# A change to a kernel

A Trainium2 kernel in raw Bass. Each change is traced through the code before it is run; then its result is given, and at the end why.

## The inputs

From the reference program:

~~~python
kernel_name = 'mk_hybrid_d1_jaxref_r8_f1da94'
~~~

The reference program's inputs, by name, type and shape:

~~~text
L0_attn_a_x: float32 [4, 512, 128]
L0_attn_a_qkv_w: float32 [128, 384]
L0_attn_a_qkv_b: float32 [384]
L0_attn_a_qn_scale: float32 [8]
L0_attn_a_qn_bias: float32 [8]
L0_attn_a_kn_scale: float32 [8]
L0_attn_a_kn_bias: float32 [8]
L0_attn_a_ttt_gate: float32 [128, 512]
L0_attn_a_ttt_val: float32 [128, 512]
L0_attn_a_ttt_proj: float32 [512, 128]
L0_attn_a_proj_w: float32 [128, 128]
L0_attn_a_proj_b: float32 [128]
L0_attn_b_g: float32 [1, 1, 128]
L0_attn_b_b: float32 [1, 1, 128]
L0_attn_b_w_qkv: float32 [128, 3072]
L0_attn_b_w_out: float32 [1024, 128]
L0_attn_b_b_out: float32 [128]
L0_ffn_We: float32 [8, 128, 128]
L0_ffn_be: float32 [8, 128]
L0_ffn_Wg: float32 [128, 8]
L0_ffn_bg: float32 [8]
~~~

## The kernel

This version passes the check below. Parts that the changes do not touch are left out, as marked.

~~~python
from contextlib import ExitStack
import concourse.bass as bass
from concourse import mybir
F32 = mybir.dt.float32
F32R = mybir.dt.float32r
BF16 = mybir.dt.bfloat16
ALU = mybir.AluOpType
ACT = mybir.ActivationFunctionType
AX = mybir.AxisListType
P = 128
BATCH, SEQ = 4, 512
TOK = BATCH * SEQ
NT = TOK // P
TPB = SEQ // P
QH, QD = 16, 8
HID = 4 * P
NC = HID // P
# ... lines 18 to 21 left out
HEADS, DH = 16, 64
NP = HEADS // 2
FRAME = 32
NE = 8
LN_EPS = 1e-5
NEG = -1e30
class Tile:
    def __init__(self, i, j, base=0):
        self.i, self.j, self.base = i, j, base
        self.ring = j % 2
    def done(self, n=1, k=1):
        return self.i * (2 * k) + (self.j * k + n + self.base * k)
    def cols(self, width=P):
        return bass.ds(self.i * (2 * width) + self.j * width, width)
    def number(self):
        return 2 * self.i + self.j if isinstance(self.i, int) else None
# ... lines 38 to 41 left out
def pipeline(e, *stages, count=NT):
    last = max(lag for lag, _ in stages)
    start = last + last % 2
    def turn(i, j, base):
        for lag, step in stages:
            if i is not None or 0 <= j - lag < count:
                step(Tile(0 if i is None else i, j - lag, base))
    def run(base=0):
        for s in range(start):
            turn(None, s, base)
        if start < count:
            with e.Fori(start // 2, count // 2) as i:
                for j in range(2):
                    turn(i, j, base)
        for s in range(max(start, count), count + last):
            turn(None, s, base)
    return run
class Chain:
    def __init__(self, e, sem, start=0):
        self.e, self.sem, self.n = e, sem, start
    def __call__(self, ins):
        ins.then_inc(self.sem, 1)
        self.n += 1
        self.e.wait_ge(self.sem, self.n)
        return self.n
def mm3(e, out, ah, al, bh, bl, start=True, stop=True):
    e.matmul(out, ah, bh, start=start, stop=False)
    e.matmul(out, ah, bl, start=False, stop=False)
    return e.matmul(out, al, bh, start=False, stop=stop)
class Kernel:
    def __init__(self, nc, ctx, args, out):
        self.nc, self.ctx = nc, ctx
        self.a, self.out = args, out
        sb, ps = self.sb, self.ps
        self.x = sb("x", [P, NT, P])
        self.ident = sb("ident", [P, P])
        self.ones = sb("ones", [P, P])
        self.mean = sb("mean", [P, NT])
        self.rstd = sb("rstd", [P, NT])
        self.stats = sb("stats", [P, NT, 6])
# ... lines 82 to 88 stand in the diff
        self.lng, self.lnb = sb("lng", [P, 1]), sb("lnb", [P, 1])
        self.s_late, self.s_bias, self.s_parts = self.sem("late"), self.sem("bias"), self.sem("parts")
        self.gradient_sems()
        self.schulz_sems()
    def first_attention_tensors(self, ctx):
        sb = lambda name, shape, dt=F32: ctx.enter_context(self.nc.sbuf_tensor(name, shape, dt))
        self.qkv = sb("qkv", [P, NT, 3 * P])
        self.qkT = sb("qkT", [P, 2, TOK])
        self.ssq = sb("ssq", [P, NT * 2 * QH])
        self.gv = sb("gv", [P, 2 * HID])
        self.gvh, self.gvl = sb("gvh", [P, 2 * HID], F32R), sb("gvl", [P, 2 * HID], F32R)
        self.proj, self.projT = sb("proj", [P, NC, P]), sb("projT", [P, HID])
        self.pTh, self.pTl = sb("pTh", [P, HID], F32R), sb("pTl", [P, HID], F32R)
        self.zeros = sb("zeros", [P, HID], BF16)
        self.be = sb("be", [P, NT, P])
        self.pw, self.pb = sb("proj_w", [P, P]), sb("proj_b", [P, 1, P])
        self.wqkv = sb("wqkv", [P, 3 * HEADS * DH])
    def sb(self, name, shape, dt=F32):
        return self.ctx.enter_context(self.nc.sbuf_tensor(name, shape, dt))
    def ps(self, name, shape, dt=F32):
        return self.ctx.enter_context(self.nc.psum_tensor(name, shape, dt))
    def sem(self, name):
        return self.ctx.enter_context(self.nc.semaphore(name))
    def take_stats(self, e, tile):
        return e.bn_stats(self.stats[:, bass.ds(tile, 1), :], self.x[:, bass.ds(tile, 1), :])
    def ln_vector(self, e, s_var, s_root, s_ln):
        st, w = self.stats, self.lnw
        c = Chain(e, s_ln)
        c(e.tensor_tensor(w[:, 0, :], st[:, :, 1], st[:, :, 4], ALU.subtract))
        c(e.tensor_tensor(w[:, 1, :], w[:, 0, :], w[:, 0, :], ALU.mult))
        c(e.tensor_tensor(w[:, 2, :], st[:, :, 2], st[:, :, 5], ALU.add))
        c(e.scalar_tensor_tensor(w[:, 3, :], w[:, 1, :], P / 4.0, w[:, 2, :], ALU.mult, ALU.add))
        c(e.tensor_scalar(w[:, 3, :], w[:, 3, :], 1.0 / P, LN_EPS, ALU.mult, ALU.add))
        e.sem_inc(s_var, 1)
        c(e.tensor_tensor(w[:, 0, :], st[:, :, 1], st[:, :, 4], ALU.add))
        c(e.tensor_scalar(self.mean[:, :], w[:, 0, :], 0.5, None, ALU.mult))
        e.wait_ge(s_root, 1)
        c(e.reciprocal(self.rstd[:, :], w[:, 1, :]))
        return c.n
    def ln_scalar(self, e, s_var, s_root):
        e.preload_act_table(ACT.Sqrt)
        e.wait_ge(s_var, 1)
        e.activation(self.lnw[:, 1, :], self.lnw[:, 3, :], ACT.Sqrt).then_inc(s_root, 1)
    def qkv_phase(self):
        nc, sem = self.nc, self.sem
        x, qkv, qkT, ident, ssq = self.x, self.qkv, self.qkT, self.ident, self.ssq
        s_x = [sem(f"p_x{g}") for g in range(BATCH)]
        s_w, s_unit, s_fast, s_cst = sem("p_w"), sem("p_unit"), sem("p_fast"), sem("p_cst")
        s_stat, s_var, s_root, s_ln, s_shift = (sem("p_" + n) for n in ("stat", "var", "root", "ln", "shift"))
        s_xn, s_xT, s_xTs, s_qkv, s_out, s_sq, s_ss, s_rt, s_gd, s_inv, s_m, s_s, s_b, s_T, s_e, s_k = (
            sem("p_" + n) for n in "xn xT xTs qkv out sq ss rt gd inv m s b T e k".split())
        s_pt, s_ptc, s_pre = sem("p_pt"), sem("p_ptc"), sem("p_pre")
        with ExitStack() as c:
            sb = lambda n, s, d=F32: c.enter_context(nc.sbuf_tensor("p_" + n + "_", s, d))
            ps = lambda n, s, d=F32: c.enter_context(nc.psum_tensor("p_" + n + "_", s, d))
            w, bias = sb("w", [P, 3 * P]), sb("bias", [P, 3 * P])
            scale, shift_ = sb("scale", [P, 2, QD]), sb("shift", [P, 2, QD])
            scale_all, shift_all = sb("scale_all", [P, 2 * P]), sb("shift_all", [P, 2 * P])
            xn, xTs = sb("xn", [P, 2, P]), sb("xTs", [P, 2, P])
# ... lines 148 to 152 left out
            psT = [ps(f"T{r}", [P, 2, P]) for r in range(2)]
            psP = ps("P", [P, NC, P])
            block = c.enter_context(nc.Block())
            xsrc = self.a["L0_attn_a_x"].rearrange("b (t p) d -> p (b t) d", p=P)
            row = lambda name: self.a[name].rearrange("(a n) -> a n", a=1)
# ... lines 158 to 172 left out
            def _(pool):
# ... lines 174 to 186 left out
                wide = lambda ap: ap.rearrange("p (a d) -> p a d", d=P)
# ... lines 188 to 206 left out
            def _(act):
# ... lines 208 to 213 left out
                def norm(t):
                    act.wait_ge(s_xT, t.done())
                    act.activation(xn[:, t.ring, :], x[:, tile(t), :].rearrange("p a d -> p (a d)"), ACT.Identity,
                                   bias=nmr[:, tile(t)], scale=self.rstd[:, tile(t)]).then_inc(s_xn, 1)
                def copy(t):
                    act.wait_ge(s_xT, t.done() + 2)
                    act.activation(xTs[:, t.ring, :], psX[t.ring][:, :], ACT.Copy).then_inc(s_xTs, 1)
# ... lines 221 to 227 left out
                def take(t):
                    act.wait_ge(s_T, t.done() + 2)
                    act.activation(qkT[:, :, t.cols()], psT[t.ring][:, :, :], ACT.Copy).then_inc(s_e, 1)
                def keep(t):
                    act.wait_ge(s_b, t.done() + 2)
                    act.activation(qkv[:, tile(t), P:2 * P], u[:, t.ring, P:2 * P], ACT.Copy).then_inc(s_k, 1)
# ... lines 234 to 251 left out
                def turn(t):
                    pe.wait_ge(s_b, t.done() + 2)
                    pe.wait_ge(s_e, t.done())
                    pe.transpose(psT[t.ring][:, 0, :], u[:, t.ring, 0:P], ident[:, :])
                    pe.transpose(psT[t.ring][:, 1, :], u[:, t.ring, P:2 * P], ident[:, :]).then_inc(s_T, 1)
# ... lines 257 to 294 left out
    def gradient_phase(self, step):
        nc, qkv, qkT, g = self.nc, self.qkv, self.qkT, self.g
        base = step * NT
        with ExitStack() as c:
# ... lines 299 to 317 left out
                    pool.sem_inc(g["sp"], 2)
# ... lines 319 to 326 left out
                    pool.tensor_tensor(sp_[:, t.ring, :], s_[:, t.ring, :], t1[:, t.ring, :], ALU.subtract).then_inc(g["sp"], 1)
# ... lines 328 to 358 left out
            def _(pe):
# ... lines 360 to 387 left out
                def turn_d(t):
                    pe.wait_ge(g["d"], t.done())
                    pe.transpose(dTp, d[:, t.ring, :], self.ident[:, :]).then_inc(g["DT"], 1)
                def back(t):
# ... lines 392 to 394 left out
                    mm3(pe, psD[:, :], dTh[:, t.ring, :], dTl[:, t.ring, :], self.pTh[:, :], self.pTl[:, :]).then_inc(g["DH"], 1)
                def add(n, src, ready):
# ... lines 397 to 410 left out
            def _(dve):
                if step == 0:
                    for n in ("sw", "dTl", "dg"):
                        dve.sem_inc(g[n], 1)
                    dve.sem_inc(g["du"], 2)
                def swish(t):
                    dve.wait_ge(g["sig"], t.done())
                    dve.wait_ge(g["du"], t.done())
                    dve.tensor_tensor(sw[:, t.ring, :], psG[:, :], s_[:, t.ring, :], ALU.mult).then_inc(g["sw"], 1)
                def hidden(t):
# ... lines 421 to 423 left out
                    dve.tensor_tensor(h[:, t.ring, :], sw[:, t.ring, :], u_[:, t.ring, :], ALU.mult).then_inc(g["h"], 1)
                def fall(t):
                    dve.scalar_tensor_tensor(t1[:, t.ring, :], s_[:, t.ring, :], 1.0, sw[:, t.ring, :],
                                             ALU.subtract, ALU.mult).then_inc(g["t1"], 1)
                def error(t):
                    dve.wait_ge(g["PR"], t.done())
                    dve.tensor_tensor(d[:, t.ring, :], pred, qkv[:, bass.ds(t.i * 2 + t.j, 1), 2 * P:3 * P],
                                      ALU.subtract).then_inc(g["d"], 1)
                def dT_low(t):
                    dve.wait_ge(g["dTh"], t.done())
                    dve.tensor_tensor(dTl[:, t.ring, :], dTp, dTh[:, t.ring, :].bitcast(F32), ALU.subtract).then_inc(g["dTl"], 1)
                def grad_val(t):
                    dve.wait_ge(g["DH"], t.done())
                    dve.tensor_tensor(du[:, t.ring, :], psD[:, :], sw[:, t.ring, :], ALU.mult).then_inc(g["du"], 1)
                def grad_gate(t):
                    dve.wait_ge(g["w1"], t.done() + 2)
                    dve.tensor_tensor(dg[:, t.ring, :], psD[:, :], w1[:, t.ring, :], ALU.mult).then_inc(g["dg"], 1)
                pipeline(dve, (1, swish), (2, error), (1, hidden), (2, dT_low), (1, fall), (2, grad_val), (2, grad_gate))(base)
    USED = ("xt", "x", "scaled", "p0", "t0", "a1", "p1", "q1", "xt2", "x2", "a2",
            "p2", "t2", "a3", "p3", "t3", "a4", "p4", "q4", "new", "newT")
    LATE_LOADS = 10 + NT
    def load_later_weights(self, sp):
        row = lambda name: self.a[name].rearrange("(a n) -> a n", a=1)
        loads = [
            (self.we[:, :].rearrange("d (e o) -> d e o", e=NE), self.a["L0_ffn_We"].rearrange("e d o -> d e o")),
# ... lines 449 to 455 stand in the diff
            (self.pw[:, :], self.a["L0_attn_a_proj_w"]),
            (self.pb[:, 0, :], row("L0_attn_a_proj_b").broadcast_to([P, P])),
        ]
        for dst, src in loads:
            sp.dma_start(dst, src).then_inc(self.s_late, 16)
        sp.wait_ge(self.s_bias, 1)
        for t in range(NT):
            sp.dma_start(self.be[t * NE:(t + 1) * NE, t, :], self.a["L0_ffn_be"]).then_inc(self.s_late, 16)
    def part_later_weights(self, pool):
        wide = lambda ap: ap.rearrange("p (a d) -> p a d", d=P)
        times = lambda ap, n=NE: ap[:, :].unsqueeze(1).broadcast_to([P, n, P])
        v = slice(2 * HEADS * DH, 3 * HEADS * DH)
        pool.wait_ge(self.s_late, 16 * self.LATE_LOADS)
        c = Chain(pool, self.s_parts)
        for src, high, low in ((self.we[:, :], self.weh[:, :], self.wel[:, :]),
# ... lines 471 to 476 stand in the diff
        self.parts_done = c.n
    def part_attention_weights(self, pool):
        wide = lambda ap: ap.rearrange("p (a d) -> p a d", d=P)
        qk = slice(0, 2 * HEADS * DH)
        c = Chain(pool, self.s_parts, self.parts_done)
        c(pool.tensor_tensor(wide(self.wh[:, qk]), wide(self.wqkv[:, qk]),
                             self.ones[:, :].unsqueeze(1).broadcast_to([P, 2 * NE, P]), ALU.mult))
        c(pool.tensor_tensor(self.wl[:, qk], self.wqkv[:, qk], self.wh[:, qk].bitcast(F32), ALU.subtract))
    def schulz_sems(self):
        self.used = [self.sem(f"ns_used{m}") for m in range(3)]
        self.made = [self.sem(f"ns_made{m}") for m in range(3)]
        self.s_trace, self.s_norm, self.s_root, self.s_rate, self.s_nsv = (
            self.sem("ns_" + n) for n in ("trace", "norm", "root", "rate", "v"))
        self.s_gh, self.s_ph, self.s_lo = self.sem("ns_gh"), self.sem("ns_ph"), self.sem("ns_lo")
    def schulz_phase(self, step):
        nc, acc, ident = self.nc, self.acc, self.ident
        used, made = self.used, self.made
        def after(m, name):
            names = self.USED[:len(self.USED) - (m < 2)]
            return step * len(names) + names.index(name) + 1
        def result(m, name):
            names = [n for n in self.USED[:len(self.USED) - (m < 2)] if n not in ("xt", "scaled")]
            return step * len(names) + names.index(name) + 1
        with ExitStack() as c:
            sb = lambda n, s, d=F32: c.enter_context(nc.sbuf_tensor(f"n{step}_{n}", s, d))
            XT, X, XT2, X2 = (sb(n, [P, 3, NC, P]) for n in ("XT", "X", "XT2", "X2"))
            A, T1, T, Q = (sb(n, [P, 3, P]) for n in ("A", "T1", "T", "Q"))
            Pm = sb("P", [P, 2, 3, P])
# ... lines 505 to 511 left out
            def _(pool):
                if step == TTT_STEPS - 1:
                    self.part_later_weights(pool)
                for m in range(2):
                    half = slice(m * HID, (m + 1) * HID)
                    pool.wait_ge(self.s_gh, 2 * step + m + 1)
                    pool.tensor_tensor(self.gvl[:, half], self.gv[:, half], self.gvh[:, half].bitcast(F32),
                                       ALU.subtract).then_inc(self.s_lo, 1)
            @block.tensor
            def _(pe):
# ... lines 522 to 525 left out
                def square(k):
                    for m in range(3):
                        pe.wait_ge(used[m], after(m, f"a{k}" if k else "scaled"))
                        pe.matmul(small[m][:, 1, :], A[:, m, :], A[:, m, :], start=True, stop=True).then_inc(made[m], 1)
                def times_a(k, with_q=False):
                    for m in range(3):
# ... lines 532 to 534 left out
                        pe.matmul(small[m][:, 2, :], Pm[:, k % 2, m, :], A[:, m, :], start=True, stop=True).then_inc(made[m], 1)
# ... lines 536 to 583 left out
            def _(act):
                def copy(m, dst, src, name):
                    if name != "xt":
                        act.wait_ge(made[m], result(m, name))
                    act.activation(dst, src, ACT.Copy).then_inc(used[m], 1)
# ... lines 589 to 609 left out
                for m in range(2):
                    act.wait_ge(used[m], after(m, "new"))
                    half = slice(m * HID, (m + 1) * HID)
# ... lines 613 to 673 left out
    def query_phase(self):
        nc, sem, x, qkT = self.nc, self.sem, self.x, self.qkT
        names = "pw pwc qh ql gu sig sw h o xb x".split()
        q = {n: sem("q_" + n) for n in names}
        with ExitStack() as c:
            sb = lambda n, s, d=F32: c.enter_context(nc.sbuf_tensor("q_" + n + "_", s, d))
            ps = lambda n, s, d=F32: c.enter_context(nc.psum_tensor("q_" + n + "_", s, d))
# ... lines 681 to 686 left out
            rows = lambda b: x[:, b.cols(TPB), :]
            chunked = lambda lag, step: [(lag, lambda b, n=n: step(b, n)) for n in range(NC)]
            @block.gpsimd
            def _(pool):
                def add_bias(b):
                    pool.tensor_tensor(rows(b), rows(b), self.pb[:, :, :].broadcast_to([P, TPB, P]), ALU.add).then_inc(q["xb"], 1)
# ... lines 693 to 695 left out
            def _(act):
                act.preload_act_table(ACT.Sigmoid)
                act.sem_inc(q["gu"], 2 * NC)
                def high(b):
                    act.wait_ge(q["gu"], b.done(0, NC) + NC)
                    act.activation(qh[:, b.ring, :], qkT[:, 0, b.cols(SEQ)], ACT.Copy).then_inc(q["qh"], 1)
# ... lines 702 to 705 left out
                def fold(b):
                    if b.number() == 0:
                        act.wait_ge(q["pw"], 1)
                        act.activation(pw[:, :, :], psW[:, :, :], ACT.Copy).then_inc(q["pwc"], 1)
                pipeline(act, (0, high), (0, fold), *chunked(1, sigmoid), count=BATCH)()
            @block.tensor
            def _(pe):
# ... lines 713 to 715 left out
                def gate_up(b, n):
# ... lines 717 to 719 left out
                    for half, ps_ in ((0, psG), (1, psU)):
                        cols = slice(half * HID + n * P, half * HID + n * P + P)
# ... lines 722 to 737 left out
            def _(dve):
                dve.sem_inc(q["sw"], 2)
                dve.sem_inc(q["h"], 2)
                dve.sem_inc(q["x"], 1)
                def low(b):
                    dve.wait_ge(q["qh"], b.done())
                    dve.tensor_tensor(ql[:, b.ring, :], qkT[:, 0, b.cols(SEQ)], qh[:, b.ring, :].bitcast(F32),
                                      ALU.subtract).then_inc(q["ql"], 1)
                def swish(b, n):
                    dve.wait_ge(q["sig"], b.done(n + 1, NC))
                    dve.wait_ge(q["h"], b.done(n + 1, NC))
                    dve.tensor_tensor(sw[:, n % 2, :], psG[:, n % 2, :], sg[:, n % 2, :], ALU.mult).then_inc(q["sw"], 1)
                def hidden(b, n):
                    dve.wait_ge(q["sw"], b.done(n + 1, NC) + 2)
                    if n == 0 and b.number() not in (0, 1):
                        dve.wait_ge(q["o"], b.done(NC, NC) - 2 * NC)
                    dve.tensor_tensor(hT[:, b.ring, n, :], psU[:, n % 2, :], sw[:, n % 2, :], ALU.mult).then_inc(q["h"], 1)
                def add(b):
                    dve.wait_ge(q["o"], b.done(NC, NC))
                    dve.wait_ge(q["xb"], b.done())
                    dve.tensor_tensor(rows(b), rows(b), psO[:, :, :], ALU.add).then_inc(q["x"], 1)
                def stats(b):
                    dve.wait_ge(q["x"], b.done() + 1)
                    for n in range(TPB):
                        self.take_stats(dve, b.i * (2 * TPB) + b.j * TPB + n)
                stages = []
                for a, b in zip(chunked(1, swish), chunked(1, hidden)):
                    stages += [a, b]
                pipeline(dve, (0, low), *stages, (2, add), (2, stats), count=BATCH)()
    def moe_phase(self, nth):
        nc, x, ident = self.nc, self.x, self.ident
        own = []
        def sem(n):
# ... lines 771 to 805 stand in the diff
            def _(pool):
# ... lines 807 to 990 stand in the diff
    PAIRS = BATCH * NP
    GROUPS = ((3,), (2,), (1, 0))
    NG = len(GROUPS)
    FIRST_BLOCK = {3: 0, 2: 4, 1: 7, 0: 9}
    BLOCKS = 10
    class Group:
        def __init__(self, n):
            self.n = n
            self.pair, self.g = divmod(n, Kernel.NG)
            self.b, self.p = divmod(self.pair, NP)
            self.par = self.pair % 2
            self.tiles = Kernel.GROUPS[self.g]
            self.blocks = slice(Kernel.FIRST_BLOCK[self.tiles[0]] * P,
                                (Kernel.FIRST_BLOCK[self.tiles[-1]] + self.tiles[-1] + 1) * P)
# ... lines 1005 to 1007 left out
        def heads(self):
            for h in range(2):
                for r, qt in enumerate(self.tiles):
                    first = Kernel.FIRST_BLOCK[qt] * P
                    yield h, qt, slice(first, first + (qt + 1) * P), (0, 2, 4)[self.g] + h * len(self.tiles) + r
    def attention_phase(self):
        nc, x, ident = self.nc, self.x, self.ident
        names = ("var root ln cst xn xb xT xa xh xl pq pk pv po qe ke ve oe S mx ex rs ns TA TB eA eB PV oT res").split()
        t = {n: self.sem("t_" + n) for n in names}
        Group = self.Group
        with ExitStack() as c:
            sb = lambda n, s, d=F32: c.enter_context(nc.sbuf_tensor("t_" + n + "_", s, d))
            ps = lambda n, s, d=F32: c.enter_context(nc.psum_tensor("t_" + n + "_", s, d))
            wh, wl, wout, bout, lng, lnb = self.wh, self.wl, self.wout, self.bout, self.lng, self.lnb
            mask = sb("mask", [P, SEQ])
            xn, xT = sb("xn", [P, TPB, P]), sb("xT", [P, SEQ])
            xh, xl = sb("xh", [P, 2, SEQ], F32R), sb("xl", [P, 2, SEQ], F32R)
# ... lines 1025 to 1030 left out
            psS, psT, psO, psP = ps("S", [P, 3, 512]), ps("T", [P, 2, 512]), ps("O", [P, 512]), ps("P", [P, 2, 512])
            block = c.enter_context(nc.Block())
            flat = lambda ap: ap.rearrange("p a d -> p (a d)")
            LT, LV = 3, 4
            N = self.PAIRS * self.NG
            STEPS = N + LV
            def at(n, lag):
# ... lines 1038 to 1050 left out
            for pair in range(self.PAIRS):
                if pair + 1 < self.PAIRS:
                    uses += [("q", pair + 1), ("k", pair + 1)]
                if values(pair):
                    b, half, n = values(pair)
# ... lines 1056 to 1064 left out
            def bank(kind, n):
# ... lines 1066 to 1072 left out
            def _(pool):
# ... lines 1074 to 1077 left out
                def add_bias(b):
                    pool.wait_ge(t["xn"], b + 1)
                    rows = x[:, b * TPB:(b + 1) * TPB, :]
                    pool.tensor_tensor(rows, rows, bout[:, :, :].broadcast_to([P, TPB, P]), ALU.add).then_inc(t["xb"], 1)
# ... lines 1082 to 1095 left out
            def _(act):
# ... lines 1097 to 1106 left out
                def exps(G):
                    for k, (h, qt, cols, n) in enumerate(G.heads()):
                        act.wait_ge(t["mx"], G.op0 + k + 1)
                        act.activation(pr[:, G.par, h, cols], pr[:, G.par, h, cols], ACT.Exp, bias=nmin[:, G.par, n:n + 1],
                                       scale=-1.0, accum_out=rsum[:, G.par, n:n + 1]).then_inc(t["ex"], 1)
# ... lines 1112 to 1116 left out
                for s in range(STEPS):
                    G, T = at(s, 0), at(s, LT)
# ... lines 1119 to 1127 left out
            def _(pe):
# ... lines 1129 to 1134 left out
                def project(pair, kind, first, done):
                    b, p = divmod(pair, NP)
                    cols = slice(first + p * P, first + p * P + P)
# ... lines 1138 to 1164 left out
                def turn(G):
                    for h, done, free in ((0, t["TA"], t["eA"]), (1, t["TB"], t["eB"])):
                        pe.wait_ge(t["ns"], 2 * G.n + h + 1)
                        if G.n:
                            pe.wait_ge(free, G.n)
                        for k in range(0, G.width, P):
                            at_ = G.blocks.start + k
                            last = pe.transpose(psT[:, h, k:k + P], pr[:, G.par, h, at_:at_ + P], ident[:, :])
                        last.then_inc(done, 1)
                def weigh(G):
                    pe.wait_ge(t["eA"], G.n + 1)
                    pe.wait_ge(t["eB"], G.n + 1)
                    if G.g == 0:
                        pe.wait_ge(t["ve"], G.b * 8 + (G.p // TPB) * TPB + TPB)
                        if G.pair:
                            pe.wait_ge(t["oT"], G.pair)
                    for qt in G.tiles:
                        for n in range(qt + 1):
                            for h in range(2):
                                d = slice(h * DH, h * DH + DH)
                                at_ = (self.FIRST_BLOCK[qt] + n) * P
                                last = pe.matmul(psO[d, qt * P:qt * P + P], v[:, G.b % 2, n, G.p * P + h * DH:G.p * P + h * DH + DH],
                                                 pT[:, G.par, h, at_:at_ + P], start=(n == 0), stop=(n == qt))
                    if G.g == 2:
                        last.then_inc(t["PV"], 1)
# ... lines 1190 to 1202 left out
                for s in range(STEPS):
                    G, T, O = at(s, 0), at(s, LT), at(s, LV)
# ... lines 1205 to 1225 left out
            def _(dve):
# ... lines 1227 to 1237 left out
                    dve.tensor_tensor(xl[:, b % 2, :], xT[:, :], xh[:, b % 2, :].bitcast(F32), ALU.subtract).then_inc(t["xl"], 1)
# ... lines 1239 to 1270 left out
                def stats(r):
                    dve.wait_ge(t["res"], r + 1)
                    self.take_stats(dve, r)
# ... lines 1274 to 1279 left out
                for s in range(STEPS):
                    G, R, T, O = at(s, 0), at(s, 1), at(s, LT), at(s, LV + 1)
# ... lines 1282 to 1319 left out
                k.acc = sums.enter_context(nc.psum_tensor("acc", [P, 3, NC, P], F32))
# ... lines 1321 to 1349 left out
~~~

## The check

Each version is built for the chip and then run in the instruction-level simulator with its race detector on. The run must end, and the outputs must be finite and agree with the reference within bounds. A version can fail by a data race, a semaphore race, a deadlock, NaN or inf, wrong values, a read of memory that it has not written, or a refusal by the build. The simulator fills memory that was never written with NaN and refuses most reads of bytes that still belong to an earlier tile.

## Change 1, to the kernel above

~~~diff
--- before.py
+++ after.py
@@ -82,7 +82,8 @@
         self.lnw = sb("lnw", [P, 4, NT])
         self.we = sb("we", [P, NE * P])
         self.weh, self.wel = sb("weh", [P, NE * P], F32R), sb("wel", [P, NE * P], F32R)
-        self.wg, self.bg = sb("wg", [P, NE]), sb("bg", [NE, 1])
+        self.wg, self.bg = sb("wg", [P, NE]), sb("bg", [P, 1, NE])
+        self.wgh, self.wgl = sb("wgh", [P, NE], F32R), sb("wgl", [P, NE], F32R)
         self.beh, self.bel = sb("beh", [P, NT * P], F32R), sb("bel", [P, NT * P], F32R)
         self.wh, self.wl = sb("wh", [P, 3 * HEADS * DH], F32R), sb("wl", [P, 3 * HEADS * DH], F32R)
         self.wout, self.bout = sb("wout", [P, NP, P]), sb("bout", [P, 1, P])
@@ -449,7 +450,7 @@
             (self.wqkv[:, :], self.a["L0_attn_b_w_qkv"]),
             (self.wout[:, :, :], self.a["L0_attn_b_w_out"].rearrange("(n p) d -> p n d", p=P)),
             (self.wg[:, :], self.a["L0_ffn_Wg"]),
-            (self.bg[:, :], self.a["L0_ffn_bg"].rearrange("(n a) -> n a", a=1)),
+            (self.bg[:, 0, :], row("L0_ffn_bg").broadcast_to([P, NE])),
             (self.bout[:, 0, :], row("L0_attn_b_b_out").broadcast_to([P, P])),
             (self.lng[:, :], self.a["L0_attn_b_g"].rearrange("a b d -> d (a b)")),
             (self.lnb[:, :], self.a["L0_attn_b_b"].rearrange("a b d -> d (a b)")),
@@ -471,6 +472,8 @@
                                (self.wqkv[:, v], self.wh[:, v], self.wl[:, v])):
             c(pool.tensor_tensor(wide(high), wide(src), times(self.ones), ALU.mult))
             c(pool.tensor_tensor(low, src, high.bitcast(F32), ALU.subtract))
+        c(pool.tensor_tensor(self.wgh[:, :], self.wg[:, :], self.ones[:, 0:NE], ALU.mult))
+        c(pool.tensor_tensor(self.wgl[:, :], self.wg[:, :], self.wgh[:, :].bitcast(F32), ALU.subtract))
         be = self.be[:, :, :].rearrange("p t d -> p (t d)")
         c(pool.tensor_tensor(wide(self.beh[:, :]), self.be[:, :, :], times(self.ones, NT), ALU.mult))
         c(pool.tensor_tensor(self.bel[:, :], be, self.beh[:, :].bitcast(F32), ALU.subtract))
@@ -771,35 +774,43 @@
             own.append(nc.alloc_semaphore(f"m{nth}_{n}"))
             return own[-1]
         s_var, s_root, s_ln = sem("var"), sem("root"), sem("ln")
-        s_xn, s_xT, s_xTs, s_keep, s_L, s_l = (sem(n) for n in ("xn", "xT", "xTs", "keep", "L", "l"))
-        s_sh, s_e, s_c, s_wT, s_wTs, s_B, s_xb = (sem(n) for n in ("sh", "e", "c", "wT", "wTs", "B", "xb"))
-        s_hi, s_lo, s_E, s_y, s_z, s_z2, s_z3, s_x, s_out = (sem(n) for n in ("hi", "lo", "E", "y", "z", "z2", "z3", "x", "out"))
-        s_prio, s_w, s_lT, s_lTs = sem("prio"), sem("w"), sem("lT"), sem("lTs")
-        ACT_E = 4
+        s_xn, s_xT, s_xh, s_xl, s_L, s_lg, s_sh, s_e, s_c = (sem(n) for n in "xn xT xh xl L lg sh e c".split())
+        s_prio, s_wT, s_wh, s_wl, s_B, s_xb = (sem(n) for n in "prio wT wh wl B xb".split())
+        s_E, s_y, s_a, s_z, s_x, s_out = (sem(n) for n in "E y a z x out".split())
+        ON_DVE = 5
         with ExitStack() as c:
             sb = lambda n, s, d=F32: c.enter_context(nc.sbuf_tensor(f"m{nth}_{n}_", s, d))
             ps = lambda n, s, d=F32: c.enter_context(nc.psum_tensor(f"m{nth}_{n}_", s, d))
-            weh, wel, wg, bg, beh, bel = self.weh, self.wel, self.wg, self.bg, self.beh, self.bel
-            xn, xTs, xnT = sb("xn", [P, 2, TPB, P]), sb("xTs", [P, 2, SEQ]), sb("xnT", [P, TOK])
+            weh, wel, beh, bel, wgh, wgl = self.weh, self.wel, self.beh, self.bel, self.wgh, self.wgl
+            xn = sb("xn", [P, 2, TPB, P])
+            xh, xl = sb("xh", [P, TOK], F32R), sb("xl", [P, TOK], F32R)
             prio, logit, gate, gate2, eq, sel, sel2, wt = (sb(n, [P, NT, NE]) for n in
                                                            ("prio", "logit", "gate", "gate2", "eq", "sel", "sel2", "wt"))
             m1, m2, pm, tot, rtot = (sb(n, [P, NT]) for n in ("m1", "m2", "pm", "tot", "rtot"))
-            lTs = sb("lTs", [NE, 2, SEQ])
             wTh, wTl = sb("wTh", [P, P], F32R), sb("wTl", [P, P], F32R)
-            xh, xl = sb("xh", [P, 2, P], F32R), sb("xl", [P, 2, P], F32R)
-            y, z, z2, z3 = sb("y", [P, 2, NE * P]), sb("z", [P, 2, 4 * P]), sb("z2", [P, 2, 2 * P]), sb("z3", [P, 2, P])
-            psT, psL = ps("T", [P, 2, 512]), ps("L", [P, 2, 512])
-            psE = ps("E", [P, 2, NE * P])
+            y, z = sb("y", [P, 4, (NE - ON_DVE) * P]), sb("z", [P, 4, P])
+            a, b = sb("a", [P, 4, P]), sb("b", [P, 4, P])
+            psAll = ps("A", [P, 8, 512])
+            psT, psL = psAll[:, 0:2, :], psAll[:, 2:4, :]
             block = c.enter_context(nc.Block())
-            tile = lambda t: bass.ds(t.i * 2 + t.j, 1)
-            FIRST = [Tile(0, j) for j in range(2)]
-            later = lambda step: lambda t: None if t.number() in (0, 1) else step(t)
+            banks = (psT[:, 1, :], psL[:, 0, :], psL[:, 1, :], psT[:, 0, :])
+            block_of = lambda g: slice(g * SEQ, g * SEQ + SEQ)
+            tile_of = lambda t: slice(t * P, t * P + P)
+            weight = lambda t, e: wt[:, t, e:e + 1]
+            def experts_of(t, first, count=1):
+                at = (4, 6, 0, 2)[t % 4] + first * P // 512
+                return psAll[:, at, first * P % 512:first * P % 512 + count * P]
+            def sums(t, k):
+                if t == 0 and k % 2 == 0:
+                    return k // 2 + 1
+                turn = t + k % 2
+                return 3 + 5 * (turn - 1) + ((k // 2 + 1) if turn == NT else k + 1)
             @block.sync
             def _(sp):
                 if nth == 1:
                     dst = self.out.rearrange("b (t p) d -> p (b t) d", p=P)
                     for g in range(BATCH):
-                        sp.wait_ge(s_x, (g + 1) * TPB + 2)
+                        sp.wait_ge(s_x, (g + 1) * TPB)
                         sp.dma_start(dst[:, g * TPB:(g + 1) * TPB, :], x[:, g * TPB:(g + 1) * TPB, :]).then_inc(s_out, 16)
                     sp.wait_ge(s_out, 16 * BATCH)
             @block.gpsimd
@@ -807,184 +818,155 @@
                 for n in range(NE):
                     last = pool.memset(prio[:, :, n:n + 1], float(NE - n))
                 last.then_inc(s_prio, 1)
-                pool.sem_inc(s_keep, 2)
-                def keep(g):
-                    pool.wait_ge(s_xTs, g.done())
-                    split = lambda ap: ap.rearrange("p (t d) -> p t d", d=P)
-                    pool.tensor_tensor(split(xnT[:, g.cols(SEQ)]), split(xTs[:, g.ring, :]),
-                                       self.ones[:, :].unsqueeze(1).broadcast_to([P, TPB, P]), ALU.mult).then_inc(s_keep, 1)
-                pipeline(pool, (0, keep), count=BATCH)()
-                def add_half(t):
-                    pool.wait_ge(s_y, t.done() + 2)
-                    pool.wait_ge(s_w, t.done() + 2)
-                    pool.wait_ge(s_z2, t.done())
-                    pool.tensor_tensor(z[:, t.ring, :], y[:, t.ring, 0:4 * P], y[:, t.ring, 4 * P:8 * P], ALU.add).then_inc(s_z, 1)
-                def low(t):
-                    pool.wait_ge(s_hi, t.done())
-                    pool.tensor_tensor(xl[:, t.ring, :], xnT[:, t.cols()], xh[:, t.ring, :].bitcast(F32), ALU.subtract).then_inc(s_lo, 1)
-                pool.sem_inc(s_z, 2)
-                pipeline(pool, (0, low), (2, add_half))()
+                def close(t):
+                    pool.wait_ge(s_a, max(sums(t, ON_DVE - 1), sums(t, ON_DVE - 2)))
+                    pool.tensor_tensor(x[:, t, :], a[:, t % 4, :], b[:, t % 4, :], ALU.add).then_inc(s_x, 1)
+                for t in range(NT):
+                    r = t % 4
+                    if t > 1:
+                        close(t - 2)
+                    pool.wait_ge(s_y, t + 1)
+                    if t > 3:
+                        pool.wait_ge(s_a, sums(t - 4, 1))
+                    pool.tensor_tensor(z[:, r, :], y[:, r, 0:P], y[:, r, P:2 * P], ALU.add).then_inc(s_z, 1)
+                    pool.wait_ge(s_z, 2 * t + 1)
+                    pool.tensor_tensor(z[:, r, :], z[:, r, :], y[:, r, 2 * P:3 * P], ALU.add).then_inc(s_z, 1)
+                close(NT - 2)
+                close(NT - 1)
             @block.scalar
             def _(act):
                 self.ln_scalar(act, s_var, s_root)
-                def copy(t):
-                    act.wait_ge(s_xT, t.done() + 2)
-                    act.wait_ge(s_keep, t.done())
-                    act.wait_ge(s_lT, t.done())
-                    act.activation(xTs[:, t.ring, :], psT[:, t.ring, :], ACT.Copy).then_inc(s_xTs, 1)
-                def take_logits(g):
-                    act.wait_ge(s_lT, g.done() + 2)
-                    act.wait_ge(s_L, g.done())
-                    act.activation(lTs[:, g.ring, :], psL[0:NE, g.ring, :], ACT.Identity, bias=bg[:, :]).then_inc(s_lTs, 1)
-                act.sem_inc(s_lT, 2)
-                act.sem_inc(s_L, 2)
-                act.sem_inc(s_lTs, 2)
-                pipeline(act, (0, copy), (1, take_logits), count=BATCH)()
-                def high(t):
-                    act.wait_ge(s_E, t.done())
-                    act.activation(xh[:, t.ring, :], xnT[:, t.cols()], ACT.Copy).then_inc(s_hi, 1)
-                act.sem_inc(s_E, 2)
-                act.sem_inc(s_w, 2)
+                for g in range(BATCH):
+                    act.wait_ge(s_xT, g + 1)
+                    act.activation(xh[:, block_of(g)], psT[:, g % 2, :], ACT.Copy).then_inc(s_xh, 1)
                 act.preload_act_table(ACT.Exp)
-                act.wait_ge(s_keep, 1 + 2)
-                for t in FIRST:
-                    high(t)
                 act.wait_ge(s_sh, 1)
                 act.activation(gate[:, :, :], logit[:, :, :], ACT.Exp).then_inc(s_e, 1)
-                act.wait_ge(s_keep, BATCH + 2)
-                def weights_high(t):
-                    if t.number() == 0:
-                        act.wait_ge(s_wT, 1)
-                        act.activation(wTh[:, :], psT[:, 0, 0:P], ACT.Copy).then_inc(s_wTs, 1)
-                def weigh_last(t):
-                    act.wait_ge(s_E, t.done() + 2)
-                    act.wait_ge(s_z, t.done())
-                    for n in range(NE - ACT_E, NE):
-                        cols = slice(n * P, n * P + P)
-                        last = act.activation(y[:, t.ring, cols], psE[:, t.ring, cols], ACT.Copy,
-                                              scale=wt[:, tile(t), n:n + 1].rearrange("p a e -> p (a e)"))
-                    last.then_inc(s_w, 1)
-                pipeline(act, (0, later(high)), (1, weights_high), (2, weigh_last))()
+                act.wait_ge(s_wT, 1)
+                act.activation(wTh[:, :], psT[:, 0, 0:P], ACT.Copy).then_inc(s_wh, 1)
+                for t in range(NT):
+                    act.wait_ge(s_E, t + 1)
+                    if t > 3:
+                        act.wait_ge(s_z, 2 * t - 6)
+                    for k in range(NE - ON_DVE):
+                        e = ON_DVE + k
+                        last = act.activation(y[:, t % 4, tile_of(k)], experts_of(t, e), ACT.Copy, scale=weight(t, e))
+                    last.then_inc(s_y, 1)
             @block.tensor
             def _(pe):
-                def turn(t):
-                    pe.wait_ge(s_xn, t.done())
-                    if t.number() not in (0, 1):
-                        pe.wait_ge(s_xTs, t.done(-1))
+                def turn(g):
+                    pe.wait_ge(s_xn, g + 1)
+                    if g > 1:
+                        pe.wait_ge(s_xl, g - 1)
                     for n in range(TPB):
-                        last = pe.transpose(psT[:, t.ring, n * P:n * P + P], xn[:, t.ring, n, :], ident[:, :])
+                        last = pe.transpose(psT[:, g % 2, tile_of(n)], xn[:, g % 2, n, :], ident[:, :])
                     last.then_inc(s_xT, 1)
                 def logits(g):
-                    pe.wait_ge(s_xTs, g.done())
-                    pe.wait_ge(s_lTs, g.done())
-                    pe.matmul(psL[0:NE, g.ring, :], wg[:, :], xTs[:, g.ring, :], start=True, stop=True).then_inc(s_lT, 1)
-                def turn_logits(g):
-                    pe.wait_ge(s_lTs, g.done() + 2)
-                    pe.wait_ge(s_l, g.done())
-                    for n in range(TPB):
-                        last = pe.transpose(psE[:, g.ring, n * NE:n * NE + NE], lTs[:, g.ring, n * P:n * P + P], ident[0:NE, 0:NE])
-                    last.then_inc(s_L, 1)
-                def weights(t):
-                    if t.number() == 0:
-                        pe.wait_ge(s_c, 1)
-                        pe.transpose(psT[:, 0, 0:P], wt[:, :, :].rearrange("p t e -> p (t e)"), ident[:, :]).then_inc(s_wT, 1)
-                        pe.wait_ge(s_wTs, 2)
-                        for n, bank in enumerate((psT[:, 1, :], psL[:, 0, :], psL[:, 1, :], psT[:, 0, :])):
-                            cols = slice(n * SEQ, n * SEQ + SEQ)
-                            last = mm3(pe, bank, wTh[:, :], wTl[:, :], beh[:, cols], bel[:, cols])
-                        last.then_inc(s_B, 1)
-                pipeline(pe, (0, turn), (1, logits), (2, turn_logits), count=BATCH)()
-                pe.wait_ge(s_l, BATCH + 2)
+                    pe.wait_ge(s_xl, g + 1)
+                    for t in range(g * TPB, (g + 1) * TPB):
+                        last = mm3(pe, psL[:, 0, t * NE:t * NE + NE], xh[:, tile_of(t)], xl[:, tile_of(t)], wgh[:, :], wgl[:, :])
+                    if g == BATCH - 1:
+                        last.then_inc(s_L, 1)
                 def experts(t):
-                    pe.wait_ge(s_lo, t.done())
-                    pe.wait_ge(s_y, t.done())
-                    pe.wait_ge(s_w, t.done())
+                    if t > 3:
+                        pe.wait_ge(s_y, t - 3)
+                        pe.wait_ge(s_a, max(sums(t - 4, ON_DVE - 1), sums(t - 4, ON_DVE - 2)))
+                    elif t > 1:
+                        pe.wait_ge(s_xb, BATCH)
                     for half in range(2):
                         cols = slice(half * 512, half * 512 + 512)
-                        last = mm3(pe, psE[:, t.ring, cols], xh[:, t.ring, :], xl[:, t.ring, :], weh[:, cols], wel[:, cols])
+                        last = mm3(pe, experts_of(t, 4 * half, 4), xh[:, tile_of(t)], xl[:, tile_of(t)], weh[:, cols], wel[:, cols])
                     last.then_inc(s_E, 1)
-                pipeline(pe, (0, experts), (1, weights))()
+                def biases():
+                    pe.wait_ge(s_c, 1)
+                    pe.transpose(psT[:, 0, 0:P], wt[:, :, :].rearrange("p t e -> p (t e)"), ident[:, :]).then_inc(s_wT, 1)
+                    pe.wait_ge(s_wl, 1)
+                    for n, bank in enumerate(banks):
+                        mm3(pe, bank, wTh[:, :], wTl[:, :], beh[:, block_of(n)], bel[:, block_of(n)]).then_inc(s_B, 1)
+                turn(0)
+                for g in range(BATCH):
+                    if g + 1 < BATCH:
+                        turn(g + 1)
+                    logits(g)
+                experts(0)
+                experts(1)
+                biases()
+                for t in range(2, NT):
+                    experts(t)
             @block.vector
             def _(dve):
-                n = self.ln_vector(dve, s_var, s_root, s_ln)
-                dve.sem_inc(s_xT, 2)
-                dve.sem_inc(s_l, 2)
-                dve.sem_inc(s_y, 2)
-                def norm(t):
-                    dve.wait_ge(s_xT, t.done())
+                n_ln = self.ln_vector(dve, s_var, s_root, s_ln)
+                def norm(g):
+                    if g > 1:
+                        dve.wait_ge(s_xT, g - 1)
                     for n in range(TPB):
-                        r = bass.ds(t.i * (2 * TPB) + t.j * TPB + n, 1)
-                        last = dve.tensor_scalar(xn[:, t.ring, n, :], x[:, r, :].rearrange("p a d -> p (a d)"), self.mean[:, r],
-                                                 self.rstd[:, r], ALU.subtract, ALU.mult)
+                        r = g * TPB + n
+                        last = dve.tensor_scalar(xn[:, g % 2, n, :], x[:, r, :], self.mean[:, r:r + 1], self.rstd[:, r:r + 1],
+                                                 ALU.subtract, ALU.mult)
                     last.then_inc(s_xn, 1)
-                def keep_logits(g):
-                    dve.wait_ge(s_L, g.done() + 2)
-                    dve.tensor_copy(logit[:, bass.ds(g.i * (2 * TPB) + g.j * TPB, TPB), :],
-                                    psE[:, g.ring, 0:TPB * NE].rearrange("p (t e) -> p t e", e=NE)).then_inc(s_l, 1)
-                pipeline(dve, (0, norm), (3, keep_logits), count=BATCH)()
+                def low(g):
+                    dve.wait_ge(s_xh, g + 1)
+                    dve.tensor_tensor(xl[:, block_of(g)], psT[:, g % 2, :], xh[:, block_of(g)].bitcast(F32),
+                                      ALU.subtract).then_inc(s_xl, 1)
+                norm(0)
+                for g in range(BATCH):
+                    if g + 1 < BATCH:
+                        norm(g + 1)
+                    low(g)
                 wide = lambda ap: ap[:, :].unsqueeze(2).broadcast_to([P, NT, NE])
-                g = Chain(dve, s_ln, n)
-                dve.wait_ge(s_l, BATCH + 2)
-                g(dve.tensor_reduce(m1[:, :], logit[:, :, :], AX.X, ALU.max))
+                chain = Chain(dve, s_ln, n_ln)
+                dve.wait_ge(s_L, 1)
+                chain(dve.tensor_tensor(logit[:, :, :], psL[:, 0, 0:NT * NE].rearrange("p (t e) -> p t e", e=NE),
+                                        self.bg[:, :, :].broadcast_to([P, NT, NE]), ALU.add))
+                chain(dve.tensor_reduce(m1[:, :], logit[:, :, :], AX.X, ALU.max))
                 dve.tensor_tensor(logit[:, :, :], logit[:, :, :], wide(m1), ALU.subtract).then_inc(s_sh, 1)
+                dve.wait_ge(s_prio, 1)
                 dve.wait_ge(s_e, 1)
-                g(dve.tensor_reduce(tot[:, :], gate[:, :, :], AX.X, ALU.add))
-                g(dve.reciprocal(rtot[:, :], tot[:, :]))
-                g(dve.tensor_tensor(gate[:, :, :], gate[:, :, :], wide(rtot), ALU.mult))
-                dve.wait_ge(s_prio, 1)
                 def best(m, src, chosen):
-                    g(dve.tensor_reduce(m[:, :], src[:, :, :], AX.X, ALU.max))
-                    g(dve.tensor_tensor(eq[:, :, :], src[:, :, :], wide(m), ALU.is_equal))
-                    g(dve.tensor_tensor(eq[:, :, :], eq[:, :, :], prio[:, :, :], ALU.mult))
-                    g(dve.tensor_reduce(pm[:, :], eq[:, :, :], AX.X, ALU.max))
-                    g(dve.tensor_tensor(chosen[:, :, :], eq[:, :, :], wide(pm), ALU.is_equal))
+                    chain(dve.tensor_reduce(m[:, :], src[:, :, :], AX.X, ALU.max))
+                    chain(dve.tensor_tensor(eq[:, :, :], src[:, :, :], wide(m), ALU.is_equal))
+                    chain(dve.tensor_tensor(eq[:, :, :], eq[:, :, :], prio[:, :, :], ALU.mult))
+                    chain(dve.tensor_reduce(pm[:, :], eq[:, :, :], AX.X, ALU.max))
+                    chain(dve.tensor_tensor(chosen[:, :, :], eq[:, :, :], wide(pm), ALU.is_equal))
                 best(m1, gate, sel)
-                g(dve.scalar_tensor_tensor(gate2[:, :, :], sel[:, :, :], -2.0, gate[:, :, :], ALU.mult, ALU.add))
+                chain(dve.scalar_tensor_tensor(gate2[:, :, :], sel[:, :, :], -2.0, gate[:, :, :], ALU.mult, ALU.add))
                 best(m2, gate2, sel2)
-                g(dve.tensor_tensor(tot[:, :], m1[:, :], m2[:, :], ALU.add))
-                g(dve.reciprocal(rtot[:, :], tot[:, :]))
-                g(dve.tensor_tensor(sel[:, :, :], sel[:, :, :], sel2[:, :, :], ALU.add))
-                g(dve.tensor_tensor(sel[:, :, :], sel[:, :, :], gate[:, :, :], ALU.mult))
+                chain(dve.tensor_tensor(tot[:, :], m1[:, :], m2[:, :], ALU.add))
+                chain(dve.reciprocal(rtot[:, :], tot[:, :]))
+                chain(dve.tensor_tensor(sel[:, :, :], sel[:, :, :], sel2[:, :, :], ALU.add))
+                chain(dve.tensor_tensor(sel[:, :, :], sel[:, :, :], gate[:, :, :], ALU.mult))
                 dve.tensor_tensor(wt[:, :, :], sel[:, :, :], wide(rtot), ALU.mult).then_inc(s_c, 1)
-                dve.wait_ge(s_c, 1)
-                dve.sem_inc(s_z2, 2)
-                dve.sem_inc(s_z3, 2)
-                dve.sem_inc(s_x, 2)
-                def add_bias(t):
-                    if t.number() == 0:
-                        dve.wait_ge(s_wTs, 1)
-                        dve.tensor_tensor(wTl[:, :], psT[:, 0, 0:P], wTh[:, :].bitcast(F32), ALU.subtract).then_inc(s_wTs, 1)
-                    if t.number() == 2:
-                        dve.wait_ge(s_B, 1)
-                        for n, bank in enumerate((psT[:, 1, :], psL[:, 0, :], psL[:, 1, :], psT[:, 0, :])):
-                            rows = x[:, n * TPB:(n + 1) * TPB, :].rearrange("p t d -> p (t d)")
-                            last = dve.tensor_tensor(rows, bank, rows, ALU.add)
-                        last.then_inc(s_xb, 1)
-                def weigh(t):
-                    dve.wait_ge(s_E, t.done() + 2)
-                    dve.wait_ge(s_z, t.done())
-                    first, cols = NE - ACT_E, slice(0, (NE - ACT_E) * P)
-                    dve.tensor_tensor(y[:, t.ring, cols].rearrange("p (e o) -> p e o", o=P),
-                                      psE[:, t.ring, cols].rearrange("p (e o) -> p e o", o=P),
-                                      wt[:, tile(t), 0:first].rearrange("p a e -> p (a e)").unsqueeze(2).broadcast_to([P, first, P]),
-                                      ALU.mult).then_inc(s_y, 1)
-                def add_quarter(t):
-                    dve.wait_ge(s_z, t.done() + 2)
-                    dve.wait_ge(s_z3, t.done())
-                    dve.tensor_tensor(z2[:, t.ring, :], z[:, t.ring, 0:2 * P], z[:, t.ring, 2 * P:4 * P], ALU.add).then_inc(s_z2, 1)
-                def add_eighth(t):
-                    dve.wait_ge(s_z2, t.done() + 2)
-                    dve.wait_ge(s_x, t.done())
-                    dve.tensor_tensor(z3[:, t.ring, :], z2[:, t.ring, 0:P], z2[:, t.ring, P:2 * P], ALU.add).then_inc(s_z3, 1)
-                def add_x(t):
-                    dve.wait_ge(s_z3, t.done() + 2)
-                    dve.wait_ge(s_xb, 1)
-                    dve.tensor_tensor(x[:, tile(t), :], x[:, tile(t), :], z3[:, t.ring, :], ALU.add).then_inc(s_x, 1)
+                dve.wait_ge(s_wh, 1)
+                dve.tensor_tensor(wTl[:, :], psT[:, 0, 0:P], wTh[:, :].bitcast(F32), ALU.subtract).then_inc(s_wl, 1)
+                for n, bank in enumerate(banks):
+                    rows = x[:, n * TPB:(n + 1) * TPB, :].rearrange("p t d -> p (t d)")
+                    dve.wait_ge(s_B, n + 1)
+                    dve.tensor_tensor(rows, bank, rows, ALU.add).then_inc(s_xb, 1)
                 def stats(t):
-                    dve.wait_ge(s_x, t.done() + 2)
-                    self.take_stats(dve, t.i * 2 + t.j)
-                last = ((6, stats),) if nth == 0 else ()
-                pipeline(dve, (2, weigh), (1, add_bias), (3, add_quarter), (4, add_eighth), (5, add_x), *last)()
+                    dve.wait_ge(s_x, t + 1)
+                    self.take_stats(dve, t)
+                def take(t, e):
+                    if e == 0:
+                        dve.wait_ge(s_E, t + 1)
+                        dve.wait_ge(s_xb, t // TPB + 1)
+                        if t > 3:
+                            dve.wait_ge(s_x, t - 3)
+                    if e == 1:
+                        dve.wait_ge(s_z, 2 * t + 2)
+                    if e > 1:
+                        dve.wait_ge(s_a, sums(t, e - 2))
+                    acc = (a, b)[e % 2][:, t % 4, :]
+                    so_far = (x[:, t, :], z[:, t % 4, :])[e] if e < 2 else acc
+                    dve.scalar_tensor_tensor(acc, experts_of(t, e), weight(t, e), so_far, ALU.mult, ALU.add).then_inc(s_a, 1)
+                for t in range(NT + 1):
+                    for e in range(ON_DVE):
+                        if 0 <= t - e % 2 < NT:
+                            take(t - e % 2, e)
+                    if nth == 0 and t > 3:
+                        stats(t - 4)
+                if nth == 0:
+                    for t in range(NT - 3, NT):
+                        stats(t)
         if nth == 0:
             nc.clear_and_free_semaphores(own)
             nc.all_engine_barrier()
~~~

### Trace

1. The diff, in order.
 - `bg` becomes `[P, 1, NE]`, and `wgh`/`wgl` are new F32R `[P, NE]`.
 - The `bg` load is now a row broadcast over 128 partitions.
 - Pool splits `wg` into high and low, giving two more `s_parts` increments.
 - The MoE semaphores are renamed. `psAll` is `[P, 8, 512]`, with `psT` = banks 0-1 and `psL` = banks 2-3. `xh`/`xl` now cover all tokens. `y`, `z`, `a`, `b` have four slots.
 - Pool runs `z` sums and `close`. ACT runs `xh`, exp, `wTh` and experts 5-7. PE runs turns, logits, experts and biases. DVE runs norm, low, routing and experts 0-4.
 - Loops are static and the priming `sem_inc` calls are gone. The softmax normalisation is removed.

2. Loads. Is `LATE_LOADS = 10 + NT` still right? The list holds `we`, seven in the hunk (`wqkv, wout, wg, bg, bout, lng, lnb`), `pw` and `pb`, which makes 10. `row(...)` gives `[1, NE]` and broadcasts as `pb` does. Pool reads `wg` after `wait_ge(self.s_late, 16 * self.LATE_LOADS)`. `ones[:, 0:NE]` matches 8 columns. `Chain` waits after each operation, and `parts_done = c.n` follows the longer chain. Any consumer's wait on `s_parts` is in omitted lines.

3. Space. Arrays unique to the old MoE, per partition: `xTs` 4096, `xnT` 8192, `lTs` 4096, `xh`+`xl` 2048, `y` 8192, `z` 4096, `z2` 2048, `z3` 1024, total 33792 bytes. New: `xh`+`xl` 16384, `y` 6144, `z`, `a`, `b` 2048 each, total 28672. The phase shrinks, and the globals grow by under 100 bytes. PSUM was 2+2+4 banks and is 8 now.

4. Front end. DVE runs norm0, norm1, low0, norm2 (`s_xT >= 1`), low1, norm3 (`s_xT >= 2`), low2, low3. PE runs turn0, turn1, logits0 (`s_xl >= 1`), turn2 (`s_xl >= 1`), logits1, turn3 (`s_xl >= 2`). No cycle appears. `low` waits for `s_xh`, so `s_xl` also covers ACT's read of `psT` and its write of `xh`. Slot reuse of `xn` is held by `s_xT`.

5. Logits. Sixteen `mm3` groups of 8 columns fill 128 columns of bank 2. Does a later `start=True` damage an earlier group? The Trainium skill's PSUM page says it clears bits over the bank and leaves data. Each group finishes on PE before the next starts, so the earlier sums stay. DVE reads after the last group's `s_L`. Shapes are `[128,128]` by `[128,8]` into `[128,8]`.

6. Routing values. `gate` is now exp(logit - max), with maximum 1. `gate2` subtracts 2 from the chosen entry, giving a negative value below every other. The final division by `m1 + m2` cancels the missing normalisation. The shift is outside the chain, but DVE waits for `s_e`, which follows `s_sh`. `prio` is covered by `s_prio`.

7. Biases. The transpose waits for `s_c`; ACT waits for `s_wT`; DVE waits for `s_wh`; PE waits for `s_wl`. Each bank is read after `s_B >= n + 1`. Experts 0 and 1 use banks 4-7. Tiles 2 and 3 use banks 0-3 and wait for `s_xb >= BATCH`. That closes bank reuse.

8. The `sums` arithmetic. Turn 0 issues e=0,2,4 of tile 0: 1,2,3. Turn 1 issues (1,0),(0,1),(1,2),(0,3),(1,4): 4 to 8. `sums(1,0)=3+0+1=4`, `sums(0,1)=5`, `sums(0,3)=7`. Middle: turn 8 starts after 3+35=38, so `sums(8,0)=39` and `sums(7,1)=40`. Last turn 16 issues (15,1),(15,3): 79 and 80. `sums(15,1)=3+75+1=79`, `sums(15,3)=80`. All match, and only DVE increments `s_a`.

9. Deadlock? Pool's trip t first closes t-2, needing DVE turn t-1 through e=3. That turn's e=1 needs `s_z >= 2(t-2)+2`, made in Pool trip t-2. DVE's `take(t,0)` needs `s_x >= t-3`, made by `close(t-4)` in Pool trip t-2. ACT for t needs `s_z >= 2t-6`, both sums of t-4. PE for t needs `s_y >= t-3` and turn t-3. At t=4 these are `s_z >= 2`, `s_y >= 1` and `s_a >= 7`. The dependencies always point backwards. The tail closes 14 and 15 after counts 75+... reach 80.

10. Slots and sums. `z` reuse waits for `sums(t-4,1)`; `y` reuse waits for both Pool additions; `a` and `b` reuse wait for `close(t-4)`. The second `z` addition waits for `2t+1`. Chain `a` holds x+bias and experts 0,2,4; chain `b` holds 5+6+7 and 1,3. `close` adds both into `x`: every expert once. `take(t,0)` waits for its bias block. Stats cover 0-12 in the loop and 13-15 after. The output waits for 4,8,12,16 closes, consistent with no priming of `s_x`.

11. Operands. Pool touches only SBUF. DVE has one PSUM input per instruction. Scalars are `[P,1]` F32. PE writes only PSUM.

12. Sharing a bank. `experts_of(t, 4)` lies in bank at+1, columns 0-127, and ACT's experts 5-7 are in the same bank, columns 128-511. Is `take(t,4)` ordered with ACT? It waits for `sums(t,2)` and, through `take(t,0)`, `s_E`; ACT also waits only for `s_E` on that data. The `s_z >= 2t+2` wait comes in turn t+1. So both engines may read one bank at once. The old split, experts 0-3 against 4-7, kept the banks apart. The Trainium skill's PSUM page counts read against read as a collision on the chip. Both accesses are reads of disjoint columns, so neither changes a byte; a data race in the ordinary sense is absent. Whether the detector counts two reads as a bank conflict is not shown by the printed lines. This stays open.

13. Weighing. Counts, values, shapes and slot reuse close. The riskiest new access is `take(t, 4)` beside ACT's reads in bank at+1. PE's next write to it is held by `pe.wait_ge(s_y, t - 3)` and the `s_a` wait, so only read against read remains. A detector of conflicting writes should accept it; one that flags concurrent reads of a bank would give a bank conflict. The forecast is a pass, with that bank conflict as the main risk.

Verdict before the run: it passes the check (chance of passing: 64 in 100).

### Result

The version failed with a data race.

~~~text
PsumBankConflict: PSUM bank conflict (core 0): DVE READ(m0_A_) and the earlier Activation READ(m0_A_) both use PSUM bank 5, partitions 0-31, and nothing orders them: the earlier instruction is Activation instruction #356 and engine DVE is only synchronized with Activation instructions through #353.
Prior Instruction I-3347 : ACT Activation out=[dt.float32@m0_y__set+256:[[1536, 128], [1, 128]]] in=[dt.float32@m0_A__set+2944:[[4096, 128], [1, 128]], 0, dt.float32@m0_wt__set+7:[[128, 128], [1, 1]], 0] func=ActivationFunctionType.Copy  update:S[m0_y]++1
Current Instruction I-3734 : DVE TensorScalarPtr wait:S[m0_a]>=2 out=[dt.float32@m0_a__set:[[512, 128], [1, 128]]] in=[dt.float32@m0_A__set+2560:[[4096, 128], [1, 128]], dt.float32@m0_wt__set+4:[[128, 128], [1, 1]], dt.float32@m0_a__set:[[512, 128], [1, 128]]] op0=AluOpType.mult reverse0=False op1=AluOpType.add reverse1=False apply_transpose=False is_tensor_scalar_addr=False is_scalar_tensor_tensor=True is_tensor_tensor_scan=False negate_second_output=False  update:S[m0_a]++1
~~~

## Trying a fix

Step 12 found this: DVE's `take(0, 4)` (`m0_wt_` +4, wait `m0_a` >= 2) reads bank 5 unordered against Activation #356 (expert 7, +2944); DVE is synchronized only through #353. The repair must make expert 4 wait for Activation's `s_y` increment for that tile.

~~~diff
--- before.py
+++ after.py
@@ -956,4 +956,6 @@
                     if e > 1:
                         dve.wait_ge(s_a, sums(t, e - 2))
+                    if e * P >= 512:
+                        dve.wait_ge(s_y, t + 1)
                     acc = (a, b)[e % 2][:, t % 4, :]
                     so_far = (x[:, t, :], z[:, t % 4, :])[e] if e < 2 else acc
~~~

The increment of `s_y` sits on the last of the three activations, so `s_y >= t + 1` puts all of ACT's reads of the bank before `take(t, 4)`, for every tile and both phases. ACT's turn t needs `s_E >= t + 1` and the sums of tile t-4, which rest on earlier DVE turns, so no cycle arises. No space or count changes. A fault that the conflict hid, likely in values or at a left-out line, is the remaining risk. Chance of passing: 86 in 100.

The patched version passed the check.

The run confirms that `dve.wait_ge(s_y, t + 1)` orders expert 4 behind ACT's reads, and the check finds no second fault; the patched version was not run on a chip. It cures the fault and gives up the overlap of `take(t, 4)` with ACT's three activations. "The repair must" is too strong: Pool's `s_z >= 2 * t + 2`, or moving expert 4 to ACT, would also order or separate the reads.

## Why change 1 failed

The deciding rule stands in the Trainium skill's PSUM page: ScalarE and VectorE collide in one bank and quadrant, reads included, even at disjoint columns. A run on a chip would be harmed when the reads overlap: an error status and wrong data. Before the change, DVE took experts 0 to 3 and ACT took 4 to 7; with four experts to a bank, each engine had its own.

The trace in hindsight. Step 12 found the pair, the bank and the missing wait, then played it down: "Both accesses are reads of disjoint columns, so neither changes a byte". That reasoning fits ordinary memory. The PSUM page it cited says that colliding readers mostly get wrong data. The step left open whether the detector counts two reads. The printed list of failures does not settle that, so the page's rule, which counts reads against reads, was the one to go by.

Step 13 repeated the error. It named the pair as the main risk, yet forecast a pass because "only read against read remains", which is a case that the page counts as a collision. Step 12 had noted that the old split kept the banks apart, but drew no conclusion from it.

The load count of step 2, the space total of step 3 and the `sums` counts of step 8 recompute correctly. The end of step 9, "75+...", is loose: `close(14)` waits for `s_a >= 77` and `close(15)` for `s_a >= 80`.

To carry over. When work on one PSUM result is re-split between ScalarE and VectorE, divide the new boundary by the bank size. If two of TensorE, ScalarE and VectorE use one bank in the same 32-partition quadrant, require a wait that orders them, even for reads of disjoint columns.
